# A change to a kernel

A Trainium2 kernel in raw Bass. Each change is traced through the code before it is run; then its result is given, and at the end why.

## The inputs

From the reference program:

~~~python
kernel_name = 'mk_seq_preln_d1_jaxref_r4_23bb2a'
~~~

The reference program's inputs, by name, type and shape:

~~~text
L0_attn_x: float32 [8, 512, 256]
L0_attn_Wq: float32 [256, 256]
L0_attn_bq: float32 [256]
L0_attn_Wk: float32 [256, 256]
L0_attn_bk: float32 [256]
L0_attn_Wv: float32 [256, 256]
L0_attn_bv: float32 [256]
L0_attn_Wo: float32 [256, 256]
L0_attn_bo: float32 [256]
L0_ffn_router_w: float32 [256, 8]
L0_ffn_router_b: float32 [8]
L0_ffn_w_c_fc: float32 [8, 256, 1024]
L0_ffn_b_c_fc: float32 [8, 1, 1024]
L0_ffn_w_gate: float32 [8, 256, 1024]
L0_ffn_b_gate: float32 [8, 1, 1024]
L0_ffn_w_c_proj: float32 [8, 1024, 256]
L0_ffn_b_c_proj: float32 [8, 1, 256]
~~~

## The kernel

This version passes the check below. Parts that the changes do not touch are left out, as marked.

~~~python
import concourse.bass as bass
from concourse import mybir
from contextlib import ExitStack
import numpy as np
F32 = mybir.dt.float32
F32R = mybir.dt.float32r
BF16 = mybir.dt.bfloat16
I32 = mybir.dt.int32
ALU = mybir.AluOpType
ACT = mybir.ActivationFunctionType
AXX = mybir.AxisListType.X
P = 128
BATCH, T, C = 8, 512, 256
TT = T // P
CK = C // P
HEADS, DH = 16, 16
GH = 4
# ... lines 18 to 20 left out
MROW = ZROW + 1
ROWS = MROW + 1
SLOTS = 8
FILLS = 12
E, K, HID = 8, 2, 1024
CAP = int(1.2 * K * T // E)
EROWS = BATCH * CAP
NSLOT = E * EROWS
HK = HID // P
EPS = 1e-5
MASKED = -1e30
RSQRT_MAGIC = float(0x5F3759DF)
# ... lines 33 to 35 left out
FIRST_LO_AT = {"dve": ((8, 0, 3), 0), "pool": ((8, 0, 3), 1)}
SECOND_BANK = ((8, 2, 6), (8, 3, 2), (9, 0, 2))
LATE_FROM = (2, 2)
COS, SIN = 0, T
IDENT = 2 * T
CAUSAL = IDENT + P
# ... lines 42 to 48 stand in the diff
    eng.wait_ge(sem, n)
def wait_apart(eng, sem, n, passed):
    wait(eng, sem, n)
    if not isinstance(n, int):
        eng.sem_inc(passed, 1)
def there(b, first, last):
    return not isinstance(b, int) or first <= b <= last
def product3(nc, out, pairs):
    terms = [(w[0], x[0]) for w, x in pairs] + [(w[1], x[0]) for w, x in pairs] + [(w[0], x[1]) for w, x in pairs]
    for i, (w, x) in enumerate(terms):
        last = nc.tensor.matmul(out, w, x, start=(i == 0), stop=(i == len(terms) - 1))
    return last
class Region:
    def __init__(self, nc, place):
        self.nc, (self.at, self.end) = nc, place
    def skip(self, size):
        self.at += size
    def take(self, name, shape, dt=F32):
        offset = self.at
        self.at += int(np.prod(shape[1:])) * (2 if dt == BF16 else 4)
        assert self.at <= self.end
        return self.nc.alloc_sbuf_tensor_at(name, shape, dt, offset=offset, align_bytes=4)[:]
def set_apart(nc, ctx, name, size):
    place = nc.sbuf_base, nc.sbuf_base + size
    ctx.enter_context(nc.sbuf_tensor(name, [P, size // 4], F32))
    assert nc.sbuf_base == place[1]
    return place
def attention_phase(nc, d, rt, block, outer):
    ctx = ExitStack()
    with ctx:
        def sb(name, shape, dt=F32):
            return ctx.enter_context(nc.sbuf_tensor(name, shape, dt))
        def sem(name):
            rt[name] = outer.enter_context(nc.semaphore(name))
            return rt[name]
        early, late, kept = (Region(nc, rt[name]) for name in ("early", "late", "kept"))
        rope_table = early.take("rope_table", [P, 2 * T])
        cos, sin = rope_table[:, COS:COS + T], rope_table[:, SIN:SIN + T]
        consts = kept.take("consts_sb", [P, NCONST - 2 * T])
# ... lines 88 to 93 stand in the diff
        tri_bf = kept.take("tri_bf", [P, P], BF16)
        ones_bf = kept.take("ones_bf", [P, P], BF16)
        zeros = early.take("zeros", [P, NSLOT * C // P // FILLS])
        wq = [early.take(f"wq_{part}", [P, CK, C], F32R) for part in ("hi", "lo")]
        wk = [early.take(f"wk_{part}", [P, CK, C], F32R) for part in ("hi", "lo")]
        wv = [early.take(f"wv_{part}", [P, CK, C], F32R) for part in ("hi", "lo")]
        wr = kept.take("wr", [P, CK, 32])
        bqk = sb("bqk", [P, 4])
        bv_all = sb("bv_all", [P, C])
        bo_all = kept.take("bo_all", [P, C])
        rb_all = kept.take("rb_all", [P, E])
        attn = late.take("attn", [P, TT, C])
        attnT = late.take("attnT", [P, CK, T])
        xr = late.take("xr", [P, TT, C])
        pv_sb = late.take("pv_sb", [P, T])
        wo = late.take("wo", [P, CK, C])
        hT = late.take("hT", [P, CK, T])
        x1 = late.take("x1", [P, TT, C])
        raw_q, raw_k = (late.take(f"raw_{side}", [P, CK, C]) for side in "qk")
        raw_v = Region(nc, (late.at, late.end)).take("raw_v", [P, CK, C])
        hn = Region(nc, (late.at - 4 * CK * C * 2, late.end)).take("hn", [P, 2, TT, C])
        x_in = early.take("x_in", [P, TT, C])
        stats1 = sb("stats1", [P, TT, 6])
        mv1 = sb("mv1", [P, TT, 2])
        rs1 = sb("rs1", [P, 3, TT])
        xn = early.take("xn", [P, TT, C])
        xnT = [early.take(f"xnT_{part}", [P, CK, T], F32R) for part in ("hi", "lo")]
        qk_b = early.take("qk_b", [P, 2, T])
# ... lines 122 to 149 left out
        ps = rt["ps"]
# ... lines 151 to 183 left out
        PIECES = {
# ... lines 185 to 224 left out
        def last_piece(b, g, u):
# ... lines 226 to 228 left out
            at = keys.index((g, u))
            for back in range(1, 2 * len(keys)):
# ... lines 231 to 233 left out
                kind, n = PIECES[gg, uu]
# ... lines 235 to 260 left out
        def _(sp):
            def load_x(b):
                wait(sp, xn_done, b)
                sp.dma_start(x_in[:], d["x"][bass.ts(b, T), :].rearrange("(t p) c -> p t c", p=P)).then_inc(ld_x, 16)
# ... lines 265 to 273 left out
            def load_first_stack(n):
                sp.wait_ge(st_first[n], 16)
                for i in range(2):
# ... lines 277 to 279 left out
                    rows = (qst, kst)[n][2 * DH * i:2 * DH * (i + 1), 0].rearrange("r h t -> r (h t)").bitcast(F32)
                    sp.dma_start(rows, (q, k)[n]).then_inc(ld_stack[0], 16)
            def load_stack(b, g):
# ... lines 283 to 285 left out
                for i in range(2):
# ... lines 287 to 289 left out
                    for stack, src in ((qst, q), (kst, k)):
                        rows = stack[2 * DH * i:2 * DH * (i + 1), g].rearrange("r h t -> r (h t)").bitcast(F32)
                        sp.dma_start(rows, src).then_inc(ld_stack[g], 16)
# ... lines 293 to 324 left out
            sp.dma_start(consts[:], d["consts"][:, 2 * T:]).then_inc(ld_const, 16)
            for i, (w_sb, name) in enumerate(((raw_q, "wqT"), (raw_k, "wkT"), (raw_v, "wvT"))):
                if i == 2:
                    sp.dma_start(rope_table, d["consts"][:, 0:2 * T]).then_inc(ld_w, 16)
# ... lines 329 to 349 left out
        def _(pe):
            mm = nc.tensor.matmul
# ... lines 352 to 364 left out
            def mask2(u):
                j = u // 2
                at = P * j - min(P * j, T - 2 * P)
# ... lines 368 to 373 left out
            def pass1(b, g, u):
# ... lines 375 to 378 left out
                for hh, bank in enumerate(scores1(u, width)):
                    h = 2 * pr + hh
                    last = mm(bank, qst[0:MROW, g, h, bass.ts(i, P)], kst[0:MROW, g, h, 0:width],
                              start=False, stop=True, skip_group_check=True)
                last.then_inc(p1_done, 1)
            def pass2(t, g, u):
# ... lines 385 to 388 left out
                if u >= PAIRED:
                    for hh in range(2):
                        last = mm(in_pairs(banks2(u)[0])[:, hh, :], kst[0:ROWS, g, 2 * pr + hh, bass.ts(j, P)], qst[0:ROWS, g, 2 * pr + hh, q0:T],
                                  start=False, stop=True, skip_group_check=True)
                    last.then_inc(p2_done, 1)
# ... lines 394 to 398 left out
            def pv(t, bt, g, j):
# ... lines 400 to 404 left out
                for h in range(GH):
                    last = mm(pvb[32 * h:32 * h + DH + 1, P * j:T], v_sb[:, bt % 2, j, GH * g + h, :], probs[:, j % 2, h, P * j:T],
                              start=(j == 0), stop=(j == TT - 1))
                last.then_inc(pv_done, 1)
            def turn(dst, src_of, n):
                for k in range(n):
                    last = nc.tensor.transpose(dst[:, bass.ts(k, P)], src_of(k), ident)
                return last
            def piece(b, g, u):
                kind, n = PIECES[g, u]
# ... lines 415 to 424 left out
                elif kind == "A":
                    wait(pe, pv_out, s - 2)
                    turn(misc, lambda k: pv_sb[:, bass.ts(k, P)], TT).then_inc(atT_done, 1)
                elif kind == "X":
                    wait(pe, xn_done, b + 2)
                    turn(misc, lambda k: xn[:, k, bass.ts(n, P)], TT).then_inc(xT_done, 1)
# ... lines 431 to 434 left out
                elif kind == "V":
                    for k in range(2):
                        last = product3(nc, misc[:, bass.ts(k, C)],
                                       [([x[:, c, bass.ts(2 * n + k, P)] for x in xnT], [w[:, c, :] for w in wv])
                                        for c in range(CK)])
                    last.then_inc(v_done, 1)
                elif kind == "T":
                    wait(pe, at_out, 4 * b)
                    turn(misc, lambda k: attn[:, k, bass.ts(n, P)], TT).then_inc(oT_done, 1)
                elif kind == "O":
                    wait(pe, oT_out, 2 * b)
                    for k in range(2):
                        for c in range(CK):
                            last = mm(misc[:, bass.ts(k, C)], attnT[:, c, bass.ts(2 * n + k, P)], wo[:, c, :],
                                      start=(c == 0), stop=(c == CK - 1))
                    last.then_inc(o_done, 1)
                elif kind == "H":
                    wait(pe, h_done, b - 1)
                    turn(misc, lambda k: hn[:, b % 2, k, bass.ts(n, P)], TT).then_inc(hT_done, 1)
                elif kind == "L":
                    wait(pe, hT_out, 2 * (b - 1))
                    for c in range(CK):
                        for k in range(TT):
                            last = mm(misc[32 * k:32 * k + 32, 0:P], wr[:, c, :], hT[:, c, bass.ts(k, P)],
                                      start=(c == 0), stop=(c == CK - 1))
                    last.then_inc(lt_done, 1)
# ... lines 461 to 463 left out
                elif kind == "F":
# ... lines 465 to 473 left out
                    for j in range(TT):
                        last = mm(out[:, :, 1, :], ones_bf[:],
                                  onehot_bf[:, j, 0:1, :].to_broadcast([P, TT, E]), start=False, stop=(j == TT - 1))
                    last.then_inc(pf_done, 1)
            def body(b):
                for g in range(4):
                    s = 4 * b + g
                    for u in range(SLOTS):
                        if (g, u) not in before_late(b):
                            continue
                        first, second = there(b, 0, 7), not isinstance(b, int) or 0 <= s - 2 <= 31
# ... lines 485 to 518 left out
        def _(act):
            A = nc.scalar.activation
            def exps(t, u):
                j, pr = u // 2, u % 2
                q0 = min(P * j, T - 2 * P)
                if u >= PAIRED:
# ... lines 525 to 527 left out
                    A(probs[:, j % 2, 2 * pr:2 * pr + 2, P * j:T],
                      in_pairs(banks2(u)[0])[:, :, P * j - q0:T - q0], ACT.Exp,
                      scale=float(DH) ** -0.5).then_inc(exp_done, 1)
                    return
                for hh in range(2):
# ... lines 533 to 535 left out
                    A(probs[:, j % 2, 2 * pr + hh, P * j:T], ps[:, banks2(u)[hh], P * j - q0:T - q0], ACT.Exp,
                      scale=float(DH) ** -0.5).then_inc(exp_done, 1)
# ... lines 538 to 583 left out
            for n in range(CK):
                act.dma_start(bqk[:, n:n + 1], d["bq"][bass.ts(n, P)].rearrange("(p a) -> p a", a=1)).then_inc(ld_w, 16)
# ... lines 586 to 591 left out
            act.dma_start(wr[:, :, 0:E], d["wr"].rearrange("(k p) n -> p k n", p=P)).then_inc(ld_w, 16)
# ... lines 593 to 615 left out
        def _(dve):
            V = nc.vector
            count = [0]
            def settle(steps_per_body, b, k, ins):
                ins.then_inc(dve_step, 1)
# ... lines 621 to 627 left out
            def layer_stats(chain, src, stats, mv, done):
                for k in range(TT):
                    ins = V.bn_stats(stats[:, k, :], src[:, k, :])
# ... lines 631 to 633 left out
                for k in range(TT):
                    ins = V.bn_aggr(mv[:, k, :], stats[:, k, :])
                ins.then_inc(done, 1)
            def normalise(dst, src, mv, rs, done):
                for k in range(TT):
                    ins = V.tensor_scalar(dst[:, k, :], src[:, k, :], mv[:, k, 0:1], rs[:, 1, k:k + 1],
                                          ALU.subtract, ALU.mult)
                ins.then_inc(done, 1)
            def root(chain, mv, rs, done):
# ... lines 643 to 645 left out
                for it in range(3):
                    chain(V.tensor_tensor(a, y, y, ALU.mult))
                    chain(V.scalar_tensor_tensor(a, a, -0.5, v, ALU.mult, ALU.mult))
                    ins = V.scalar_tensor_tensor(y, a, 1.5, y, ALU.add, ALU.mult)
                    if it < 2:
                        chain(ins)
                ins.then_inc(done, 1)
# ... lines 653 to 659 left out
            def route(chain, b, part):
                if part == 0:
                    wait(dve, lg_done, b - 1)
                    V.tensor_tensor(logits[:], misc[:, 0:P].rearrange("p (t r) -> p t r", t=TT)[:, :, 0:E],
                                    rb_all[:].unsqueeze(1).to_broadcast([P, TT, E]), ALU.add).then_inc(lg_out, 1)
# ... lines 665 to 672 left out
                V.tensor_tensor(dlt[:], top[:, 1, :], top[:, 0, :], ALU.subtract).then_inc(dlt_done, 1)
# ... lines 674 to 680 left out
            def slots(chain, b, part):
                if part == 0:
                    wait(dve, pf_done, b - 1)
                    V.tensor_tensor(posm[:], misc[:, 0:TT * K * E].rearrange("p (t k e) -> p t k e", t=TT, k=K),
                                    onehot[:], ALU.mult).then_inc(pf_out, 1)
# ... lines 686 to 697 left out
            def body_slot(chain, b, g, u):
                s = 4 * b + g
                if u == 4 and piece_there(b, g, "A"):
                    at = misc.rearrange("p (t h r) -> p t h r", t=TT, h=GH)
# ... lines 702 to 706 left out
                    V.tensor_tensor(attn[:, :, g3 * GH * DH:(g3 + 1) * GH * DH].rearrange("p t (h r) -> p t h r", h=GH),
                                    at[:, :, :, 0:DH], rden[:].unsqueeze(3).to_broadcast([P, TT, GH, DH]),
                                    ALU.mult).then_inc(at_out, 1)
# ... lines 710 to 715 left out
                if (g, u - 1) in V_AT and there(b, -1, 6):
# ... lines 717 to 719 left out
                    V.tensor_tensor(v_sb[:, (b + 1) % 2, 2 * n:2 * n + 2, :, 0:DH],
                                    bank_of(b, g, u - 1).rearrange("p (k h r) -> p k h r", k=2, h=HEADS),
                                    bv_all[:].rearrange("p (a h r) -> p a h r", a=1, h=HEADS).to_broadcast([P, 2, HEADS, DH]),
                                    ALU.add).then_inc(v_out, 1)
                if (g, u) in ((3, 2), (3, 3)) and piece_there(b, g, "O"):
# ... lines 725 to 728 left out
                    V.tensor_tensor(x1[:, 2 * n:2 * n + 2, :], bank_of(b, g, 1 + n).rearrange("p (k c) -> p k c", k=2),
                                    xr[:, 2 * n:2 * n + 2, :], ALU.add).then_inc(o_out, 1)
# ... lines 731 to 753 left out
                if (g, u) in ((1, 3), (1, 6), (2, 0), (2, 5)) and there(b, -1, 6):
# ... lines 755 to 758 left out
                    V.tensor_tensor(rope_s[:, n % 2, :], rope_s[:, n % 2, :], sin, ALU.mult).then_inc(sin_done, 1)
# ... lines 760 to 795 left out
            def split_lo(i):
                raw_w, w = ((raw_q, wq), (raw_k, wk), (raw_v, wv))[i]
                dve.wait_ge(w_high, i + 1)
                V.tensor_tensor(w[1], raw_w, w[0].bitcast(F32), ALU.subtract).then_inc(w_split, 1)
# ... lines 800 to 806 left out
            V.tensor_copy(causal_bf[:], consts[:, CAUSAL - 2 * T:CAUSAL - 2 * T + P]).then_inc(made, 1)
            V.tensor_copy(later_bf[:], consts[:, LATER - 2 * T:LATER - 2 * T + P]).then_inc(made, 1)
            V.tensor_copy(tri_bf[:], consts[:, TRI - 2 * T:TRI - 2 * T + P]).then_inc(made, 1)
# ... lines 810 to 834 left out
        def _(pool):
            G = nc.gpsimd
            def rsqrt(before, mv, rs, done, newton_step):
                k = [0]
                def step(ins):
                    k[0] += 1
                    ins.then_inc(newton_step, 1)
# ... lines 842 to 851 left out
                G.tensor_tensor(y, y, a, ALU.mult).then_inc(done, 1)
            NEWTON = 13
            def body_slot(b, g, u):
# ... lines 855 to 863 left out
                if (g, u - 1) in Q_AT and there(b, -1, 6):
# ... lines 865 to 867 left out
                    G.tensor_tensor(rope_c[:, n % 2, :], qk_b[:, n % 2, :], cos, ALU.mult).then_inc(cos_done, 1)
                first = isinstance(b, int) and b == -1
                if (g, u) in ((1, 5), (2, 2)) and first:
# ... lines 871 to 873 left out
                    G.tensor_tensor(hilo[:, n, 1, :], rope_s[:, n % 2, :], hilo[:, n, 0, :].bitcast(F32),
                                    ALU.subtract).then_inc(hilo_done, 1)
                if (g, u) in ((1, 5), (2, 0), (2, 2), (2, 7)) and not first and there(b, 0, 6):
# ... lines 877 to 882 left out
                    G.tensor_tensor(hilo[:, n, 1, :], rope_s[:, n % 2, :], hilo[:, n, 0, :].bitcast(F32),
                                    ALU.subtract).then_inc(hilo_done, 1)
# ... lines 885 to 900 left out
            def fill(n):
                flat = rt["tok"].rearrange("n c -> (n c)").rearrange("(p x) -> p x", p=P)
                pool.wait_ge(z_ready, 1)
                pool.dma_start(flat[:, bass.ts(n, zeros.shape[1])], zeros[:]).then_inc(st_zero, 16)
# ... lines 905 to 911 left out
            pool.dma_start(kst[ZROW:ROWS].rearrange("r g h t -> r (g h t)"),
                          d["rows"][1:2].bitcast(F32R).to_broadcast([2, NG * GH * T])).then_inc(ld_ones, 16)
            pool.dma_start(qst[ZROW:MROW].rearrange("r g h t -> r (g h t)"), d["rows"][0:1].bitcast(F32R))\
                .then_inc(ld_ones, 16)
            G.memset(zeros[:], 0.0).then_inc(z_ready, 1)
# ... lines 917 to 928 left out
def constants():
# ... lines 930 to 934 left out
    table = np.zeros((P, NCONST), np.float32)
    table[:, COS:COS + T] = np.cos(ang)
    table[:, SIN:SIN + T] = np.sin(ang) * np.where(dim % 2 == 0, -1.0, 1.0)[:, None]
    table[:, IDENT:IDENT + P] = np.eye(P)
    table[:, CAUSAL:CAUSAL + P] = np.where(r[None, :] > r[:, None], MASKED, 0.0)
# ... lines 940 to 945 stand in the diff
        rt[name] = outer.enter_context(nc.semaphore(name))
        return rt[name]
    region = Region(nc, rt["early"])
    raw = rt["raw"] = region.take("raw", [P, 2, 2 * HID])
    w0 = rt["w0"] = [[region.take(f"w{kind}0_{part}", [P, 2 * HID], F32R) for kind in "fgp"] for part in ("hi", "lo")]
# ... lines 951 to 953 left out
    def load_weights(sp, e, j, epar):
        src = d[("wf", "wg", "wp")[j]][e].rearrange("(k p) n -> p k n", p=P)
        dst = raw[:, (3 * epar + j) % 2, :].rearrange("p (k n) -> p k n", k=src.shape[1])
        sp.dma_start(dst, src).then_inc(ld_raw[(3 * epar + j) % 2], 16)
# ... lines 958 to 973 left out
    def split_first_lo(eng, ops, j):
        eng.wait_ge(w_half, j + 1)
        ops.tensor_tensor(w0[1][j], raw[:, j % 2, :], w0[0][j].bitcast(F32), ALU.subtract).then_inc(w_lo_done[j], 1)
# ... lines 977 to 979 left out
    rt.update(load_weights=load_weights, load_first_weights=load_first_weights,
              split_first_hi=split_first_hi, split_first_lo=split_first_lo)
# ... lines 982 to 992 left out
def expert_phase(nc, d, rt, block):
    FULL = 3 * P
    BLK = ((0, FULL), (FULL, FULL), (2 * FULL, EROWS - 2 * FULL))
    WMAX = BLK[2][1]
    RING = 12
    NT = tuple(-(-w // P) for _, w in BLK)
    TB = (0, NT[0], NT[0] + NT[1])
    NTE = sum(NT)
    OB = 5
    WP = 2 * HID // 8
    ctx = ExitStack()
    with ctx:
        def sb(name, shape, dt=F32):
            return ctx.enter_context(nc.sbuf_tensor(name, shape, dt))
        def sem(name):
            return ctx.enter_context(nc.semaphore(name))
# ... lines 1009 to 1012 left out
        b_fc, b_gate, rows = rt["b_fc"], rt["b_gate"], rt["rows"]
        b_proj = sb("b_proj", [P, 2, C])
        xh = sb("xh", [P, 2, CK, WMAX], F32R)
        xl = sb("xl", [P, 2, CK, WMAX], F32R)
        ah = sb("ah", [P, RING, WMAX], F32R)
        al = sb("al", [P, RING, WMAX], F32R)
        fc = sb("fc", [P, 2, WMAX])
        gated = sb("gated", [P, 2, WMAX])
        hid = sb("hid", [P, 2, WMAX])
        o_sb = sb("o_sb", [P, OB, C])
        ps = rt["ps"]
        FC, GATE, TURN, PROJ = 0, 2, 4, 6
# ... lines 1025 to 1028 left out
        st_o = [sem(f"st_o{i}") for i in range(OB)]
        w_split, w_ready = sem("w_slice"), rt["w_ready"]
        turned, xh_done, xl_done = sem("turned"), sem("xh_done"), sem("xl_done")
        fc_done, gate_done, fc_out, gated_done = sem("fc_done"), sem("gate_done"), sem("fc_out"), sem("gated_done")
        hid_done, ah_done, al_done = sem("hid_done"), sem("ah_done"), sem("al_done")
        LAST = E - 1
        NB = TT * K
        def in_batches(tile):
            return [tile.rearrange("p (i t c) -> p i t c", i=2, t=TT)[:, i] for i in range(2)]
        got = [half for kind in range(2) for w_ in (w_hi, w_lo) for half in in_batches(w_[0][kind][:].bitcast(F32))]
        got_late = [half for w_ in (w_hi, w_lo) for half in in_batches(w_[0][2][:].bitcast(F32))]
        spent = Region(nc, rt["early"])
        spent.skip(4 * 2 * 2 * HID)
        y_rows = [raw[:, 0, :], raw[:, 1, :], spent.take("y_spent0", [P, 2 * HID])]
# ... lines 1043 to 1049 stand in the diff
        part = sb("part", [P, BATCH * TT])
        slot_w = sb("slot_w", [P, 2, BATCH * TT])
        sorted_rows, sort_step = sem("sorted_rows"), sem("sort_step")
# ... lines 1053 to 1072 stand in the diff
            return 3 * half + (3 * par + j) // 2
        def nth_rows(half, par, n):
            return 3 * half + (3 * par + n) // 2
        def real(e):
            return not isinstance(e, int) or 0 <= e < E
        def experts(eng, body):
            body(0, 0)
            with eng.Fori(0, E // 2 - 1) as i:
                body(i, 1)
                body(i + 1, 0)
            body(E // 2 - 1, 1)
        def tiles(n):
            return [(k, min(P, BLK[n][1] - P * k)) for k in range(NT[n])]
        def side(par, n):
            return (3 * par + n) % 2
        def slots_at(name, e, off, size):
            return rt[name][bass.ds(e * EROWS + off, size), :]
        def turns(e, n, hc, at, late_at):
            if isinstance(e, int) and (e, n) == (0, 1):
                return (0, 1) if hc == late_at else ()
            return ((hc - at) // 2,) if hc in (at, at + 2) and real(step_of(e, n + 1)[0]) else ()
        def late_slots(engine, e, c):
            if isinstance(e, int) and e == 0:
                for at in LATE_SLOTS[engine].get(c, ()):
                    rt["late_slot"][engine](*at)
        @block.sync
        def _(sp):
# ... lines 1100 to 1107 left out
            def load_bias(e, epar):
                sp.dma_start(b_proj[:, epar, :], d["bp"][e].to_broadcast([P, C])).then_inc(ld_bp[epar], 16)
            def store(e, n):
                for k, size in tiles(n):
                    q = TB[n] + k
                    wait(sp, tile_out, NTE * e + q + 1)
                    sp.dma_start(slots_at("o", e, BLK[n][0] + P * k, size), o_sb[0:size, q % OB, :]).then_inc(st_o[q % OB], 16)
            def body(half, par):
                e = 2 * half + par
                for n in range(3):
                    e2, n2 = step_of(e, n + 1)
                    last_rows = isinstance(e, int) and (e, n) == (0, 1)
                    if real(e2) and not last_rows:
                        if not (isinstance(e, int) and 3 * e + n < 1):
                            sp.wait_ge(turned, 2 * (3 * e + n))
# ... lines 1123 to 1128 left out
                        store(e0, n0)
                    late_slots("sp", e, 8 * n + HK - 1)
                    if last_rows:
                        sp.wait_ge(turned, 2)
                        for landed in rt["st_tok"]:
                            sp.wait_ge(landed, 16 * NB * BATCH // 2)
# ... lines 1135 to 1140 stand in the diff
                sp.wait_ge(landed, 16 * NB * (2 - i))
            load_rows(0, 0, 0)
            sp.wait_ge(rt["pv_done"], 4 * NG * BATCH)
            for landed in rt["st_tok"]:
                sp.wait_ge(landed, 16 * NB * (BATCH // 2 - 1))
            load_bias(0, 0)
            experts(sp, body)
            store(LAST, 2)
            for stored in st_o:
                sp.wait_ge(stored, 16 * NTE // OB * E)
            sp.wait_ge(st_y, 16 * (BATCH + BATCH - FINE))
            sp.wait_ge(rt["st_x1"], 16 * BATCH)
        @block.tensor
        def _(pe):
            mm = nc.tensor.matmul
            def turn(e, half, epar, n, c):
# ... lines 1157 to 1163 left out
                for k, size in tiles(n):
                    last = nc.tensor.transpose(ps[:, TURN + c, P * k:P * k + size], rows[0:size, par, k, bass.ts(c, P)],
                                               ident[0:size, 0:size])
                last.then_inc(turned, 1)
# ... lines 1168 to 1181 left out
            def project(e, n, par):
# ... lines 1183 to 1187 left out
                for k, size in tiles(n):
                    q = TB[n] + k
                    if not (isinstance(e, int) and NTE * e + q < 2):
                        pe.wait_ge(tile_out, NTE * e + q - 1)
# ... lines 1192 to 1196 left out
                    if at_end and k == 0:
                        for hc in range(HK):
                            pe.wait_ge(al_done, 8 * (3 * e + n) + hc + 1)
                            for i, (a_, w_) in enumerate(((0, wh), (0, wl), (1, wh))):
                                last = mm(ps[0:size, PROJ + q % 2, 0:C], a[hc][a_], w_[:, hc, :],
                                          start=(hc == 0 and i == 0), stop=(hc == HK - 1 and i == 2))
                        last.then_inc(proj_done, 1)
                        continue
                    product3(nc, ps[0:size, PROJ + q % 2, 0:C],
# ... lines 1206 to 1217 left out
                            turn(e2, half2, par2, n2, c)
                        late_slots("pe", e, 8 * n + hc)
            pe.wait_ge(ld_once, 16 * 2)
            turn(0, 0, 0, 0, 0)
            late_slots("pe", 0, -2)
            turn(0, 0, 0, 0, 1)
# ... lines 1224 to 1229 stand in the diff
            src = ps[:, TURN + c, 0:width]
            if high:
                eng.wait_ge(turned, k + 1)
                nc.scalar.activation(xh[:, par, c, 0:width], src, ACT.Copy).then_inc(xh_done, 1)
            else:
                eng.wait_ge(xh_done, k + 1)
                nc.vector.tensor_tensor(xl[:, par, c, 0:width], src, xh[:, par, c, 0:width].bitcast(F32), ALU.subtract)\
                    .then_inc(xl_done, 1)
        @block.scalar
        def _(act):
            A = nc.scalar.activation
            def silu(e, n, hc):
# ... lines 1242 to 1245 left out
                width = BLK[n][1]
                act.wait_ge(gated_done, u + 1)
# ... lines 1248 to 1250 left out
            def batch_rows(name, b):
                return name[bass.ts(b, T), :].rearrange("(t p) c -> p t c", p=P)
            def load_y(b):
                if b == 0:
                    act.wait_ge(w_ready, 3 * E)
                    act.wait_ge(rt["st_x1"], 16 * BATCH)
                if b >= BATCH // 2:
# ... lines 1258 to 1270 stand in the diff
                    width = BLK[n][1]
                    for hc in range(HK):
                        u = 8 * (3 * e + n) + hc
                        if isinstance(e, int) and e == LAST and (n, hc) in LOAD_Y_AT:
                            load_y(LOAD_Y_AT.index((n, hc)))
                        if isinstance(e, int) and e == LAST and (n, hc) in STORE_Y_AT:
                            store_y(STORE_Y_AT.index((n, hc)))
                        wait_apart(act, fc_done, u + 1, act_passed)
                        if not (isinstance(e, int) and u < 2):
                            wait_apart(act, gated_done, u - 1, act_passed)
                        A(fc[:, hc % 2, 0:width], ps[:, FC + hc % 2, 0:width], ACT.Identity,
                          bias=b_fc[:, e, hc:hc + 1]).then_inc(fc_out, 1)
# ... lines 1283 to 1286 left out
                        late_slots("act", e, 8 * n + hc)
            late_slots("act", 0, -2)
            act.wait_ge(ld_once, 16 * 2)
            for c in range(CK):
                split_in(act, 0, 0, 0, c, True)
# ... lines 1292 to 1299 stand in the diff
            def hid_hi(e, n, hc):
                u = 8 * (3 * e + n) + hc
                if isinstance(e, int) and u < 0:
                    return
                e, n, hc = (e, n, hc) if hc >= 0 else (*step_of(e, n - 1), HK - 1)
                gone = NTE * e + (TB[n] if hc >= RING - HK else (-NT[2], 0, TB[1])[n])
                if not (isinstance(gone, int) and gone <= 0):
                    dve.wait_ge(proj_done, gone)
                width = BLK[n][1]
                dve.wait_ge(hid_done, u + 1)
                V.tensor_copy(ah[:, (8 * n + hc) % RING, 0:width], hid[:, hc % 2, 0:width]).then_inc(ah_done, 1)
            def hid_lo(n, hc):
                u = 8 * (3 * LAST + n) + hc
                n, hc = (n, hc) if hc >= 0 else (n - 1, HK - 1)
                width, at = BLK[n][1], (8 * n + hc) % RING
                dve.wait_ge(ah_done, u + 1)
                dve.wait_ge(al_done, u)
                V.tensor_tensor(al[:, at, 0:width], hid[:, hc % 2, 0:width], ah[:, at, 0:width].bitcast(F32),
                                ALU.subtract).then_inc(al_done, 1)
            def sort_entries(step):
                slot, prob = (rt[name][:].rearrange("p (n k) -> p k n", k=K) for name in ("slot", "prob"))
                if step > 0:
                    dve.wait_ge(sort_step, step)
                if step == 0:
# ... lines 1324 to 1329 stand in the diff
                    V.tensor_scalar(in_turn[:, 0], in_turn[:, 1], -1.0, 1.0, ALU.mult, ALU.add).then_inc(sort_step, 1)
                elif step in (3, 5):
                    k = (step - 3) // 2
                    V.tensor_tensor(share[:, k], prob[:, 0], in_turn[:, k], ALU.mult)
                    V.tensor_tensor(part[:], prob[:, 1], in_turn[:, 1 - k], ALU.mult).then_inc(sort_step, 1)
                elif step in (4, 6):
# ... lines 1336 to 1360 stand in the diff
                for k, size in tiles(n):
                    for b, kind in COMBINE_AT.get((e, n, k), ()) if isinstance(e, int) else ():
                        combine(b, kind)
                    q = TB[n] + k
                    dve.wait_ge(proj_done, NTE * e + q + 1)
                    if not (isinstance(e, int) and NTE * e + q < OB):
                        dve.wait_ge(st_o[q % OB], 16 * (NTE // OB * e + q // OB))
                    V.tensor_tensor(o_sb[0:size, q % OB, :], ps[0:size, PROJ + q % 2, 0:C], b_proj[0:size, par, :],
                                    ALU.add).then_inc(tile_out, 1)
            def body(half, par):
                e = 2 * half + par
                for n in range(3):
                    width = BLK[n][1]
                    for hc in range(HK):
                        u = 8 * (3 * e + n) + hc
                        dve.wait_ge(gate_done, u + 1)
                        dve.wait_ge(fc_out, u + 1)
                        if not (isinstance(e, int) and u < 2):
                            dve.wait_ge(hid_done, u - 1)
                        V.scalar_tensor_tensor(gated[:, hc % 2, 0:width], ps[:, GATE + hc % 2, 0:width],
                                               b_gate[:, e, hc:hc + 1], fc[:, hc % 2, 0:width],
                                               ALU.add, ALU.mult).then_inc(gated_done, 1)
                        hid_hi(e, n, hc - 1)
                        if isinstance(e, int) and e == LAST and 8 * n + hc > 0:
                            hid_lo(n, hc - 1)
                        if isinstance(e, int) and (e, n) == (0, 2):
                            sort_entries(hc)
                        e0, n0 = step_of(e, n - 1)
                        if hc == 2 and real(e0):
# ... lines 1390 to 1395 stand in the diff
                        late_slots("dve", e, 8 * n + hc)
            late_slots("dve", 0, -2)
            for c in range(CK):
                split_in(dve, 0, 0, 0, c, False)
            rt["split_first_lo"](dve, V, 2)
            late_slots("dve", 0, -1)
            experts(dve, body)
# ... lines 1403 to 1410 stand in the diff
            def hid_lo(e, n, hc):
                u = 8 * (3 * e + n) + hc
                if isinstance(e, int) and u < 0:
                    return
                n, hc = (n, hc) if hc >= 0 else ((n - 1) % 3, HK - 1)
                width, at = BLK[n][1], (8 * n + hc) % RING
                pool.wait_ge(ah_done, u + 1)
                G.tensor_tensor(al[:, at, 0:width], hid[:, hc % 2, 0:width], ah[:, at, 0:width].bitcast(F32),
                                ALU.subtract).then_inc(al_done, 1)
            def body(half, par):
# ... lines 1421 to 1424 left out
                for n in range(3):
                    for hc in range(HK):
                        ahead = real(e + 1)
                        cols = slice(WP * hc, WP * (hc + 1))
                        src = raw[:, (3 * (1 - par) + n) % 2, cols]
                        if ahead:
# ... lines 1431 to 1440 left out
                            if hc == 0:
# ... lines 1442 to 1444 left out
                                if n == 2 and not (isinstance(e, int) and e < 1):
                                    pool.wait_ge(proj_done, NTE * e)
# ... lines 1447 to 1451 left out
                        if ahead:
                            pool.wait_ge(w_split, 8 * (3 * e + n) + hc + 1)
                            ins = G.tensor_tensor(w_lo[1 - par][n][:, cols], src,
                                                  w_hi[1 - par][n][:, cols].bitcast(F32), ALU.subtract)
                            if hc == HK - 1:
                                ins.then_inc(w_ready, 1)
                        late_slots("pool", e, 8 * n + hc)
            def stored(e, b):
                for q in range(NTE):
                    n = max(n for n in range(3) if TB[n] <= q)
                    first_row = BLK[n][0] + P * (q - TB[n])
                    if b * CAP <= first_row < (b + 1) * CAP:
                        pool.wait_ge(st_o[q % OB], 16 * (NTE // OB * e + q // OB + 1))
            def gather(b, k):
                e = LAST - 1 + k
                stored(e, b)
                buf = got_late[b % len(got_late)] if k else got[b]
                if k == 1 and b == 0:
                    pool.wait_ge(proj_done, NTE * LAST)
                if k == 1 and b >= len(got_late):
                    pool.wait_ge(summed, b - len(got_late) + 1)
                there_now = e * EROWS + (b + 1) * CAP
                for t in range(TT):
                    col = b * TT + t
                    G.indirect_dma_start(
                        out=buf[:, t, :], out_offset=None, in_=rt["o"][0:there_now],
# ... lines 1478 to 1492 stand in the diff
        def dram(name, shape):
            return nc.dram_tensor(name, shape, F32, kind="Internal").ap()
        rt = {
            "qk": dram("qk_parts", [BATCH, 2, 2, C, T]),
# ... lines 1497 to 1502 stand in the diff
            "late": set_apart(nc, ctx, "late", 4 * 4 * 2 * HID),
            "kept": set_apart(nc, ctx, "kept", 4 * 1536),
            "ps": ctx.enter_context(nc.psum_tensor("ps", [P, 8, T], F32)),
            "rows": ctx.enter_context(nc.sbuf_tensor("rows", [P, 2, 4, C], F32)),
            "b_fc": ctx.enter_context(nc.sbuf_tensor("b_fc", [P, E, HK], F32)),
            "b_gate": ctx.enter_context(nc.sbuf_tensor("b_gate", [P, E, HK], F32)),
# ... lines 1509 to 1514 left out
def kernel(**inputs):
# ... lines 1516 to 1523 left out
    arrays = {
        "x": attn("x").reshape(BATCH * T, C),
# ... lines 1526 to 1544 left out
~~~

## The check

Each version is built for the chip and then run in the instruction-level simulator with its race detector on. The run must end, and the outputs must be finite and agree with the reference within bounds. A version can fail by a data race, a semaphore race, a deadlock, NaN or inf, wrong values, a read of memory that it has not written, or a refusal by the build. The simulator fills memory that was never written with NaN and refuses most reads of bytes that still belong to an earlier tile. The race detector takes semaphore waits and drains, with what follows from them, as order. Queue order serves between TensorE's matmuls and transposes, except in the row-tile case below; on another engine it does not order a compute instruction's write after an earlier compute instruction's read, whatever the distance. It also counts as data races, when nothing orders them, two engines on one PSUM bank and 32-partition quadrant, reads included; two matmuls from different row tiles of one tiling mode into one bank and quadrant; and two Pool instructions in which different Q7 cores both read or both write the same 16 partitions, the cores being counted from each operand's start partition. A wait on an engine's compute instruction covers its earlier compute instructions. Most reads of SBUF or PSUM bytes last written under another tensor's name are refused, padding included.

## Change 1, to the kernel above

~~~diff
--- before.py
+++ after.py
@@ -42,7 +42,8 @@
 LATER = CAUSAL + P
 TRI = LATER + P
 RANK = TRI + P
-NCONST = RANK + E
+INDEX = RANK + E
+NCONST = INDEX + 1
 def wait(eng, sem, n):
     if isinstance(n, int) and n <= 0:
         return
@@ -88,6 +89,7 @@
         ident = consts[:, IDENT - 2 * T:IDENT - 2 * T + P]
         rank = consts[:, RANK - 2 * T:RANK - 2 * T + E]
         rt["ident"] = ident
+        rt["index"] = consts[:, INDEX - 2 * T:INDEX - 2 * T + 1]
         ident_bf = sb("ident_bf", [P, P], BF16)
         causal_bf = sb("causal_bf", [P, P], BF16)
         later_bf = sb("later_bf", [P, P], BF16)
@@ -940,6 +942,7 @@
     table[:, LATER:LATER + P] = np.where(r[:, None] > r[None, :], MASKED, 0.0)
     table[:, TRI:TRI + P] = r[:, None] < r[None, :]
     table[:, RANK:RANK + E] = E - np.arange(E)
+    table[:, INDEX] = r
     return table
 def first_weights(nc, d, rt, outer):
     def sem(name):
@@ -1043,7 +1046,19 @@
         spent.skip(2 * 4 * 2 * HID)
         y_rows.append(spent.take("y_spent1", [P, 2 * HID]))
         y = [half for tile in y_rows for half in in_batches(tile)]
-        FINE = 5
+        FINE, PICKED = 5, 6
+        spent = Region(nc, rt["early"])
+        spent.skip(4 * 2 * 2 * HID + 4 * 2 * HID)
+        select = spent.take("select", [P, 4, T])
+        spent.skip(2 * 4 * 2 * HID)
+        ahead_rows = spent.take("ahead_rows", [P, 2, TT, C])
+        wanted = rows[:, 0].rearrange("p k c -> p (k c)")
+        high_f = sb("high_f", [P, 2 * TT])
+        def tiles_of(b):
+            return range((b * CAP - BLK[2][0]) // P, ((b + 1) * CAP - 1 - BLK[2][0]) // P + 1)
+        PICKS = [(b, k) for b in range(PICKED, BATCH) for k in tiles_of(b)]
+        def picked_out(b, t):
+            return ps[:, TT * (b - PICKED) + t, 0:C]
         row_of = sb("row_of", [P, 2, BATCH * TT], I32)
         share = sb("share", [P, 2, BATCH * TT])
         in_turn = sb("in_turn", [P, 2, BATCH * TT])
@@ -1053,20 +1068,27 @@
         got_low, got_high = ([sem(f"got_{kind}{b}") for b in range(n)] for kind, n in (("low", BATCH), ("high", FINE)))
         ld_y = [sem(f"ld_y{i}") for i in range(BATCH // 2)]
         st_y = sem("st_y")
-        summed, low_sum, half_sum = sem("summed"), sem("low_sum"), sem("half_sum")
-        got_row = [[sem(f"got_row{b}_{i}") for i in range(TT)] for b in range(FINE, BATCH)]
+        summed, low_sum = sem("summed"), sem("low_sum")
+        half_sum = [sem(f"half_sum{b}") for b in range(FINE, BATCH)]
+        got_row = [[sem(f"got_row{b}_{i}") for i in range(TT)] for b in range(FINE, PICKED)]
+        got_ahead = [sem(f"got_ahead{i}") for i in range(2)]
+        st_wanted, ld_wanted, select_done, cleared = sem("st_wanted"), sem("ld_wanted"), sem("select_done"), sem("cleared")
+        pick_done, ahead_sum = sem("pick_done"), sem("ahead_sum")
         proj_done, tile_out = sem("proj_done"), sem("tile_out")
         act_passed, pool_passed = sem("act_passed"), sem("pool_passed_e")
         LOAD_Y_AT = ((0, 0), (0, 1), (0, 2), (0, 3), (0, 4), (0, 5), (0, 7), (1, 1))
         STORE_Y_AT = ((2, 4), (2, 5))
         COMBINE_IN = {(0, 5): (2, 0), (0, 7): (3, 0), (1, 5): (7, 0), (2, 5): (2, 1)}
+        SELECT_IN = {(1, 3): (0, 1), (1, 4): (2, 3)}
+        AHEAD_IN = {(2, 3): 6, (2, 4): 7}
         COMBINE_AT = {
             (LAST - 1, 2, 2): ((0, 0),), (LAST - 1, 2, 3): ((1, 0),),
             (LAST, 0, 0): ((4, 0),), (LAST, 0, 1): ((5, 0),), (LAST, 0, 2): ((6, 0),),
             (LAST, 1, 1): ((0, 1),), (LAST, 1, 2): ((1, 1),),
             (LAST, 2, 0): ((3, 1),), (LAST, 2, 1): ((4, 1),),
         }
-        COMBINE_LAST = ((5, 1), (6, 1), (7, 1))
+        COMBINE_LAST = ((6, 0), (5, 0), (6, 1), (5, 1), (6, 2), (6, 3), (5, 2), (5, 3), (7, 0), (7, 1), (7, 2), (7, 3))
+        STORE_LAST = ((6, 0), (5, 0), (6, 1), (5, 1), (7, 0), (7, 1))
         def step_of(e, n):
             return (e - 1, 2) if n < 0 else (e + 1, 0) if n > 2 else (e, n)
         def nth_weights(half, par, j):
@@ -1135,6 +1157,12 @@
                         load_rows(e2, n2, side(par, n + 1))
                     if n == 0 and real(e + 1):
                         load_bias(e + 1, 1 - par)
+                    if isinstance(e, int) and (e, n) == (LAST, 0):
+                        sp.wait_ge(sorted_rows, 1)
+                        sp.dma_start(rt["high"], high_f[:]).then_inc(st_wanted, 16)
+                        sp.wait_ge(st_wanted, 16)
+                        sp.wait_ge(turned, 2 * (3 * LAST + 2))
+                        sp.dma_start(wanted, rt["high"].rearrange("q n -> (q n)").rearrange("(a n) -> a n", a=1).to_broadcast([P, 2 * T]))                            .then_inc(ld_wanted, 16)
             sp.dma_start(b_fc[:], d["bf"]).then_inc(ld_once, 16)
             sp.dma_start(b_gate[:], d["bg"]).then_inc(ld_once, 16)
             for i, landed in enumerate(rt["st_tok"]):
@@ -1224,6 +1252,27 @@
             late_slots("pe", 0, -1)
             experts(pe, body)
             project(E - 1, 2, 1)
+            pe.wait_ge(select_done, len(PICKS))
+            pe.wait_ge(fc_out, 24 * E)
+            pe.wait_ge(gated_done, 24 * E)
+            out_of = {k: NTE * LAST + TB[2] + k + 1 for k in range(NT[2])}
+            pe.wait_ge(tile_out, out_of[2])
+            for at in range(TT):
+                for i, (b, k) in enumerate(PICKS):
+                    if b == PICKED:
+                        last = mm(picked_out(b, at), select[:, i, bass.ts(at, P)], o_sb[:, (TB[2] + k) % OB, :],
+                                  start=(k == tiles_of(b)[0]), stop=(k == tiles_of(b)[-1]))
+                last.then_inc(pick_done, 1)
+            for i, (b, k) in enumerate(PICKS):
+                if b == PICKED:
+                    continue
+                size = tiles(2)[k][1]
+                pe.wait_ge(tile_out, out_of[NT[2] - 1])
+                for at in range(TT):
+                    last = mm(picked_out(b, at), select[0:size, i, bass.ts(at, P)], o_sb[0:size, (TB[2] + k) % OB, :],
+                              start=(k == tiles_of(b)[0]), stop=(k == tiles_of(b)[-1]))
+                    if k == tiles_of(b)[-1]:
+                        last.then_inc(pick_done, 1)
         def split_in(eng, e, n, par, c, high):
             k = 2 * (3 * e + n) + c
             width = BLK[n][1]
@@ -1258,13 +1307,11 @@
                     act.wait_ge(low_sum, b - BATCH // 2 + 1)
                 act.dma_start(y[b], batch_rows(rt["x1"], b)).then_inc(ld_y[b % (BATCH // 2)], 16)
             def store_y(b):
-                if b < FINE:
-                    act.wait_ge(summed, b + 1)
-                    act.dma_start(batch_rows(d["out"], b), y[b]).then_inc(st_y, 16)
-                    return
-                for i in range(2):
-                    act.wait_ge(half_sum, 2 * (b - FINE) + i + 1)
-                    act.dma_start(batch_rows(d["out"], b)[:, 2 * i:2 * i + 2], y[b][:, 2 * i:2 * i + 2]).then_inc(st_y, 16)
+                act.wait_ge(summed, b + 1)
+                act.dma_start(batch_rows(d["out"], b), y[b]).then_inc(st_y, 16)
+            def store_half(b, i):
+                act.wait_ge(half_sum[b - FINE], i + 1)
+                act.dma_start(batch_rows(d["out"], b)[:, 2 * i:2 * i + 2], y[b][:, 2 * i:2 * i + 2]).then_inc(st_y, 16)
             def body(half, par):
                 e = 2 * half + par
                 for n in range(3):
@@ -1292,8 +1339,10 @@
             late_slots("act", 0, -1)
             experts(act, body)
             silu(E, 0, -1)
-            for b in range(2, BATCH):
+            for b in range(2, FINE):
                 store_y(b)
+            for b, i in STORE_LAST:
+                store_half(b, i)
         @block.vector
         def _(dve):
             V = nc.vector
@@ -1324,6 +1373,7 @@
                     V.tensor_copy(slot_w[:], slot).then_inc(sort_step, 1)
                 elif step == 1:
                     V.tensor_tensor(row_of[:, 0], slot_w[:, 0], slot_w[:, 1], ALU.min)
+                    V.tensor_tensor(high_f[:], slot_w[:, 0, PICKED * TT:], slot_w[:, 1, PICKED * TT:], ALU.max)
                     V.tensor_tensor(row_of[:, 1], slot_w[:, 0], slot_w[:, 1], ALU.max).then_inc(sorted_rows, 1)
                     V.tensor_tensor(in_turn[:, 1], slot_w[:, 0], slot_w[:, 1], ALU.is_gt).then_inc(sort_step, 1)
                 elif step == 2:
@@ -1336,25 +1386,46 @@
                     k = (step - 3) // 2
                     V.tensor_tensor(share[:, k], share[:, k], part[:], ALU.add).then_inc(sort_step, 1)
             def combine(b, k):
-                fine = k == 1 and b >= FINE
                 if k == 0:
                     dve.wait_ge(ld_y[b % (BATCH // 2)], 16 * (b // (BATCH // 2) + 1))
                     dve.wait_ge(got_low[b], 16 * TT)
                 else:
                     dve.wait_ge(low_sum, b + 1)
-                    if not fine:
-                        dve.wait_ge(got_high[b], 16 * TT)
+                    dve.wait_ge(got_high[b], 16 * TT)
                 src = got_late[b % len(got_late)] if k else got[b]
                 for t in range(TT):
                     col = b * TT + t
-                    if fine:
-                        dve.wait_ge(got_row[b - FINE][t], 16)
                     ins = V.scalar_tensor_tensor(y[b][:, t, :], src[:, t, :], share[:, k, col:col + 1],
                                                  y[b][:, t, :], ALU.mult, ALU.add)
-                    if fine and t % 2 == 1:
-                        ins.then_inc(half_sum, 1)
-                if not fine:
-                    ins.then_inc((low_sum, summed)[k], 1)
+                ins.then_inc((low_sum, summed)[k], 1)
+            def combine_ahead(b):
+                dve.wait_ge(low_sum, b + 1)
+                dve.wait_ge(got_ahead[b - PICKED], 16 * TT)
+                for t in range(TT):
+                    col = b * TT + t
+                    ins = V.scalar_tensor_tensor(y[b][:, t, :], ahead_rows[:, b - PICKED, t, :], share[:, 1, col:col + 1],
+                                                 y[b][:, t, :], ALU.mult, ALU.add)
+                ins.then_inc(ahead_sum, 1)
+            def combine_last(b, t):
+                col = b * TT + t
+                if b < PICKED:
+                    dve.wait_ge(low_sum, b + 1)
+                    dve.wait_ge(got_row[b - FINE][t], 16)
+                    src = got_late[b % len(got_late)][:, t, :]
+                else:
+                    dve.wait_ge(ahead_sum, b - PICKED + 1)
+                    dve.wait_ge(pick_done, TT * (b - PICKED) + t + 1)
+                    src = picked_out(b, t)
+                ins = V.scalar_tensor_tensor(y[b][:, t, :], src, share[:, 1, col:col + 1], y[b][:, t, :], ALU.mult, ALU.add)
+                if t % 2 == 1:
+                    ins.then_inc(half_sum[b - FINE], 1)
+            def make_select(i):
+                b, k = PICKS[i]
+                dve.wait_ge(ld_wanted, 16)
+                first = float(LAST * EROWS + BLK[2][0] + P * k)
+                of_batch = wanted.rearrange("p (q b t) -> p b t q", b=2, t=TT)[:, b - PICKED]
+                V.tensor_scalar(select[:, i, :].rearrange("p (t q) -> p t q", t=TT), of_batch, first, rt["index"], ALU.subtract, ALU.is_equal)\
+                    .then_inc(select_done, 1)
             def tiles_out(e, half, n, par):
                 if n == 0:
                     dve.wait_ge(ld_bp[par], 16 * half + 16)
@@ -1390,6 +1461,11 @@
                             tiles_out(e0, half if n else half - (1 - par), n0, par if n else 1 - par)
                         if isinstance(e, int) and e == LAST and (n, hc) in COMBINE_IN:
                             combine(*COMBINE_IN[n, hc])
+                        if isinstance(e, int) and e == LAST and (n, hc) in SELECT_IN:
+                            for i in SELECT_IN[n, hc]:
+                                make_select(i)
+                        if isinstance(e, int) and e == LAST and (n, hc) in AHEAD_IN:
+                            combine_ahead(AHEAD_IN[n, hc])
                         e2, n2 = step_of(e, n + 1)
                         for c in turns(e, n, hc, 4, LAST_TURN["dve"]):
                             split_in(dve, e2, n2, side(par, n + 1), c, False)
@@ -1403,8 +1479,8 @@
             hid_hi(E, 0, -1)
             hid_lo(3, -1)
             tiles_out(LAST, LAST // 2, 2, 1)
-            for b, kind in COMBINE_LAST:
-                combine(b, kind)
+            for b, at in COMBINE_LAST:
+                combine_last(b, at)
         @block.gpsimd
         def _(pool):
             G = nc.gpsimd
@@ -1478,15 +1554,31 @@
                         in_offset=bass.IndirectOffsetOnAxis(ap=row_of[:, k, col:col + 1], axis=0),
                         bounds_check=there_now - 1, oob_is_err=False)\
                         .then_inc(got_row[b - FINE][t] if k == 1 and b >= FINE else (got_low, got_high)[k][b], 16)
+            def gather_ahead(b):
+                i, there_now = b - PICKED, LAST * EROWS
+                pool.wait_ge(low_sum, b + 1)
+                G.memset(ahead_rows[:, i], 0.0).then_inc(cleared, 1)
+                pool.wait_ge(cleared, i + 1)
+                for t in range(TT):
+                    col = b * TT + t
+                    G.indirect_dma_start(
+                        out=ahead_rows[:, i, t, :], out_offset=None, in_=rt["o"][0:there_now],
+                        in_offset=bass.IndirectOffsetOnAxis(ap=row_of[:, 1, col:col + 1], axis=0),
+                        bounds_check=there_now - 1, oob_is_err=False).then_inc(got_ahead[i], 16)
             late_slots("pool", 0, -1)
             experts(pool, body)
             pool.wait_ge(gate_done, 24 * LAST)
             pool.wait_ge(sorted_rows, 1)
             for i in range(OB):
                 pool.wait_ge(st_o[i], 16 * NTE // OB * (LAST - 1))
-            for k in range(2):
-                for b in range(BATCH):
-                    gather(b, k)
+            for b in range(BATCH):
+                gather(b, 0)
+            for b in range(2):
+                gather(b, 1)
+            for b in range(PICKED, BATCH):
+                gather_ahead(b)
+            for b in range(2, PICKED):
+                gather(b, 1)
 def build(nc, d):
     ctx = ExitStack()
     with ctx:
@@ -1497,6 +1589,7 @@
             "x1": dram("x1_rows", [BATCH * T, C]),
             "tok": dram("slot_tokens", [NSLOT, C]),
             "o": dram("slot_outputs", [NSLOT, C]),
+            "high": dram("high_rows", [P, 2 * TT]),
             "slot": ctx.enter_context(nc.sbuf_tensor("slot_all", [P, BATCH * TT * K], I32)),
             "prob": ctx.enter_context(nc.sbuf_tensor("prob_all", [P, BATCH * TT * K], F32)),
             "early": set_apart(nc, ctx, "early", 17 * 4 * HID),
~~~

### Trace

1. Hunks in order.
- Constants: `INDEX = RANK + E`, `NCONST = INDEX + 1`. One more column in `consts` (kept region), exposed as `rt["index"]` and filled with `r`.
- Expert set-up: `select` and `ahead_rows` in the early region, `wanted` over `rows[:, 0]`, `high_f`, `PICKS`, `picked_out`.
- Semaphores: `half_sum` per batch, `got_row` for batch 5 only, `got_ahead`, `st_wanted`, `ld_wanted`, `select_done`, `cleared`, `pick_done`, `ahead_sum`. New tables for the last combines and stores.
- SP: `high_f` to DRAM `high`, then broadcast back into `wanted`.
- PE: selection matmuls into banks 0 to 7 after the last projection.
- ACT: `store_half`. DVE: `high_f`, `make_select`, `combine_ahead`, `combine_last`. Pool: `gather_ahead` and a new gather order.

2. Numbers. CAP = 153, EROWS = 1224, blocks 384, 384, 456, so NT = (3, 3, 4), TB = (0, 3, 6), NTE = 10. Batch 6 owns rows 918 to 1070. (918-768)//128 = 1 and (1070-768)//128 = 2, so its tiles are 1, 2. Batch 7 owns 1071 to 1223, giving tiles 2, 3. PICKS = (6,1), (6,2), (7,2), (7,3), four entries, matching `select` of `[P, 4, T]` and SELECT_IN indices 0 to 3.

3. Constant column. `consts` grows from 520 to 521 floats. The printed kept tensors total 2084+256+256+256+1024+32 = 3908 of 6144 bytes. Some takes may be in lines left out, but the growth is 4 bytes. The load `d["consts"][:, 2 * T:]` follows NCONST. DVE already reads this tensor for `causal_bf`, so the column is written under its own name before use.

4. Early region. `raw` ends at 16384, then six tensors of 8192 bytes: hi f, g, p and lo f, g, p. `select` starts at 16384+8192 = 24576, which is hi g, i.e. `got[4]` and `got[5]`. After it, skip 16384 reaches 49152, lo g: `ahead_rows` covers `got[6]` and `got[7]`, ending at 57344 of 69632. `y_spent1` lies at 40960 to 49152, and `got_late` uses the two p tensors. There is no overlap with live y rows.

5. Does `make_select` overwrite `got[4]` while a DVE combine still reads it? Combines (4,0), (5,0), (6,0) run inside `tiles_out(LAST, ..., 0, ...)` at step n=1, hc=2. `make_select` runs at hc=3 and 4, and its own wait, `ld_wanted`, says nothing about them. DVE queue order does not close this. At hc=3, however, `hid_hi(e, n, 2)` is issued after the combines and increments `ah_done`, and then `hid_lo(1, 2)` waits `ah_done, u + 1`, exactly that copy. A wait on a compute instruction covers the earlier compute instructions of its engine, so both reads are finished.

6. `wanted`. LAST = 7 has par 1, so `side(1, 1)` = 0: rows side 0 holds block (7,1), step 22. Its two turns end at `turned` = 46, and SP waits `2 * (3 * LAST + 2)` = 46. Block (7,2) goes to side 1, so nothing reloads side 0. The DRAM round trip waits `st_wanted` 16. The Trainium skill states that only the full increment shows that DMA data has landed, and that is what is awaited. `high_f` precedes the instruction with `sorted_rows`, so SP sees it complete.

7. Can SP's new wait lock the pipeline? Rows (7,1) are loaded earlier in that same SP iteration, and the printed `store(e0, n0)` also precedes it. Turn (7,1) occurs during PE's block (7,0) and needs nothing that SP does afterwards. The remaining stores and rows (7,2) follow. The exact store step is in left-out lines, but either step that is plausible there lies before the wait. No cycle shows.

8. Layout. `high_f` is [128, 8], from columns 24 to 31 of `slot_w`. Flattened, an element is q*8 + b*4 + t, matching `"p (q b t) -> p b t q"`. `select[j, i, t*128+q]` is 1 where row minus first equals j. First is 9336 + 128k, exact in fp32. The matmul yields out[q, c] = o row of token t*128+q, the layout of `y[b][:, t, :]`. Immediate and pointer scalars are separate operands of one `tensor_scalar`, and all operands start at partition 0.

9. Split of the high row. `gather_ahead` reads `o[0:LAST * EROWS]` into zeroed rows; an index at 8568 or above is skipped and leaves 0. Expert-7 rows come only from `select`. A row contributes once. The value of a dropped slot is set in left-out lines.

10. Are the gathered experts all stored? Pool waits for experts 0 to 5, then `stored(6, b)` over b = 0..7 covers q = 0..9 (batch 5 takes q 6 and 7, batch 6 q 8, batch 7 q 9). The memset waits `low_sum` 7 or 8, so `got[6]` and `got[7]` are consumed. `cleared` i+1 precedes the DMAs. DVE waits 64 on `got_ahead[i]`, the sum of four.

11. Pool order. Gathers (0,1), (1,1) need q 0, 1, 2 of expert 7, output at step (1,2). Ahead 7 needs `low_sum` 8, set at (1,5). `combine_ahead` sits at (2,3), (2,4), after combines (0,1), (1,1) at (2,2). Gather (2,1) needs q 3, gathers (3,1), (4,1) need q 4, 5 from block 1. Gather (5,1) needs `summed` 2 and q 6, 7. No wait points forward.

12. PE picks. `o_sb` slots for q 7, 8, 9 are 2, 3, 4 and nothing later overwrites them. Batch 6 waits `tile_out` 70+6+2+1 = 79, batch 7 waits 80. The last tile reads only 72 rows of both operands, so no unwritten `o_sb` rows enter; unrelated rows meet a zero and are finite outputs.

13. PSUM. Batch 6 writes banks 0 to 3 after `fc_out` and `gated_done` reach 192 = 24*8, the last ACT and DVE reads there. Batch 7 writes banks 4 to 7 after `tile_out` 80, which covers the DVE reads of 6 and 7 and its earlier `xl` reads of 4 and 5, themselves behind `xh_done`. DVE then reads banks 0 to 3 while PE writes 4 to 7. Each output has its own bank, so a `start` there cannot clear another group's bits (the Trainium skill's zero region is one bank by the quadrants written). K = 72 exceeds 64, so row-tile separation does not arise.

14. Is the output of bank t finished when read? For batch 6, `pick_done` rises after the (6,2) matmul of each `at`, values 1 to 4; for batch 7 after (7,3), values 5 to 8. `combine_last` waits 4*(b-6)+t+1, which matches. One PSUM input and SBUF others are legal for VectorE. `ahead_sum` orders the earlier update of y.

15. Stores. `half_sum[b - FINE]` reaches 1 at t=1 and 2 at t=3. STORE_LAST order follows COMBINE_LAST. Five whole plus six half stores give 11, equal to BATCH + BATCH - FINE. `got_row` index for b=5 is 0. Semaphores rise from 13 to 15 among those replaced; the total cannot be formed.

16. Weighing: no fault was found. The riskiest new access is the `select` write over `got[4]` and `got[5]`, closed by `dve.wait_ge(ah_done, u + 1)` in `hid_lo`. Remaining doubt lies in left-out lines and the semaphore total. The forecast is a pass.

Verdict before the run: it passes the check (chance of passing: 84 in 100).

### Result

The version passed the check. It also gave the right result on a Trainium2 chip.

## Why change 1 passed

A near version failed with a data race:

~~~text
PsumBankConflict: PSUM bank conflict (core 0): DVE READ(ps) and the earlier PE WRITE(ps) both use PSUM bank 0, partitions 0-31, and nothing orders them: the earlier instruction is PE instruction #7628 and engine DVE is only synchronized with PE instructions through #7626.
Prior Instruction I-12085 :  PE Matmult out=[dt.float32@ps_set+256:[[4096, 128], [1, 256]]] in=[dt.float32@o_sb_set+768:[[1280, 128], [1, 256]], dt.float32@select_8803_set+640:[[2048, 128], [1, 128]]] start_tensor_calc=False stop_tensor_calc=True tile_size=(128, 128) tile_position=(0, 0)  update:S[pick_done]++1
[cut]
~~~

From that version to this one:

~~~diff
--- before.py
+++ after.py
@@ -1059,5 +1059,5 @@
         PICKS = [(b, k) for b in range(PICKED, BATCH) for k in tiles_of(b)]
         def picked_out(b, t):
-            return ps[:, t // 2, bass.ts(t % 2, C)] if b == PICKED else ps[:, 2 + t, 0:C]
+            return ps[:, TT * (b - PICKED) + t, 0:C]
         row_of = sb("row_of", [P, 2, BATCH * TT], I32)
         share = sb("share", [P, 2, BATCH * TT])
@@ -1268,5 +1268,5 @@
                     continue
                 size = tiles(2)[k][1]
-                pe.wait_ge(tile_out, out_of[k])
+                pe.wait_ge(tile_out, out_of[NT[2] - 1])
                 for at in range(TT):
                     last = mm(picked_out(b, at), select[0:size, i, bass.ts(at, P)], o_sb[0:size, (TB[2] + k) % OB, :],
~~~

The place where the near version broke is PSUM at the tail, where DVE's `combine_last` reads finished sums while PE is still writing later ones. `pick_done` orders DVE only behind the matmul that finishes its own `t`. Every `t` therefore needs a bank that PE has finished with. `return ps[:, TT * (b - PICKED) + t, 0:C]` gives that: batch 6 takes banks 0 to 3, batch 7 banks 4 to 7.

The near version packed two sums per bank: `ps[:, t // 2, bass.ts(t % 2, C)]`. Its message shows the result. The PE write at `ps_set+256` with `select` offset 640 = 512 + 128 is pick 1, `at` = 1, in the second half of bank 0. DVE, ordered only through #7626 (likely the last matmul of `at` = 0), reads bank 0. Different columns do not help: the rule, from the message and the PSUM page, goes by bank and quadrant.

The wider layout moves batch 7 from banks 2 to 5 into 4 to 7, including PROJ banks 6 and 7. Tile k = 3 is q = 9, read by DVE from bank 7 until `tile_out` 80. The old `out_of[k]` gave 79 for k = 2, which would let PE's first write to bank 7 precede that read; `out_of[NT[2] - 1]` waits for 80. No run of that mixture is shown.

The trace in hindsight. Step 13 decided it: "Each output has its own bank", with batch 7 held to `tile_out` 80; step 14 matched `pick_done` 1 to 8 to the reads. Recounted: CAP 153, kept 3908 bytes, `select` at 24576, `ahead_rows` at 49152 to 57344, `turned` 46, stores 11, semaphores 13 to 15. Step 16 ranked the `select` write riskiest, while the near run broke in PSUM; both were closed. Step 7 (store step), step 3 (other kept takes) and step 9 (value of a dropped slot) leaned on left-out lines. The pass settles space, semaphore total and the absence of deadlock for this version, and the chip run gave the right result.

To carry over. When one engine starts reading matmul results while TensorE still produces others, check that no result still to be written shares a bank and quadrant with one being read, unless a wait orders the two. When the results move to other banks, recheck every earlier reader of those banks against the wait.
